# A change to a kernel

A Trainium2 kernel in raw Bass. Each change is traced through the code before it is run; then its result is given, and at the end why.

## The inputs

From the reference program:

~~~python
kernel_name = 'mk_adaln_ffn_d1_seqx_r2_61f93a'
_drawn_inputs = setup_inputs
def setup_inputs(seed: int=0):
    np.random.seed(seed)
    _w = jnp.asarray
    def _rec_inputs():
        import jax
        import jax.numpy as jnp
        _rk = jax.random.key(seed)
        x = -7.109e-05 + 0.9999 * jax.random.normal(jax.random.fold_in(_rk, 1), (8, 512, 2048), jnp.float32)
        _lenS = 512 - jax.random.randint(jax.random.fold_in(_rk, 7), (8,), 0, max(1, 512 // 4) + 1, jnp.int32)
        _lenS2 = 512 - jax.random.randint(jax.random.fold_in(_rk, 8), (8,), 0, max(1, 512 // 4) + 1, jnp.int32)
        itok_B_4_50 = jax.random.randint(jax.random.fold_in(_rk, 11), (8,), 4, 51, jnp.int32)
        return (x, itok_B_4_50)
    x, itok_B_4_50 = _rec_inputs()
    def _L0_cond_setup():
        import jax, jax.numpy as jnp
        import numpy as np
        RANK = 16
        ALPHA = 16.0
        SCALING = ALPHA / RANK
        key = jax.random.key(seed)
        k1, k2, k3, k4 = jax.random.split(key, 4)
        batch, n_tok, d_in, d_out, n_adapters, rank = (8, 1024, 2048, 2048, 64, RANK)
        x = jax.random.normal(k1, (batch, n_tok, d_in), dtype=jnp.float32)
        A = jax.random.normal(k2, (n_adapters, d_out, rank), dtype=jnp.float32) * 0.02
        B = jax.random.normal(k3, (n_adapters, rank, d_in), dtype=jnp.float32)
        adapter_ids = jax.random.randint(k4, (batch,), 0, n_adapters, dtype=jnp.int32)
        return {'x': x, 'A': A, 'B': B, 'adapter_ids': adapter_ids}
    _L0_cond_all = _L0_cond_setup()
    _L0_cond_in = {k: v for k, v in _L0_cond_all.items() if k in ('A', 'B')}
    del _L0_cond_all
    def _L0_ffn_setup():
        import jax, jax.numpy as jnp
        import numpy as np
        BATCH, TOK, DIM, OUT = (4, 1024, 2048, 2048)
        E, R, TOP_K = (8, 16, 2)
        SCALING = 16.0 / R
        key = jax.random.key(seed)
        ks = jax.random.split(key, 6)
        return {'x': jax.random.normal(ks[0], (BATCH, TOK, DIM), dtype=jnp.float32), 'W_base': jax.random.normal(ks[1], (OUT, DIM), dtype=jnp.float32) / np.sqrt(DIM), 'b_base': jax.random.normal(ks[2], (OUT,), dtype=jnp.float32) * 0.01, 'W_gate': jax.random.normal(ks[3], (E, DIM), dtype=jnp.float32) * 0.01, 'A': jax.random.normal(ks[4], (E, R, DIM), dtype=jnp.float32) / np.sqrt(DIM), 'B': jax.random.normal(ks[5], (OUT, OUT // OUT * R * 0 + R), dtype=jnp.float32)[None].repeat(E, 0) * 0.0 + jax.random.normal(ks[5], (E, OUT, R), dtype=jnp.float32) * 0.02}
    _L0_ffn_all = _L0_ffn_setup()
    _L0_ffn_in = {k: v for k, v in _L0_ffn_all.items() if k in ('W_base', 'b_base', 'W_gate', 'A', 'B')}
    del _L0_ffn_all
    return {'x': x, 'itok_B_4_50': itok_B_4_50, 'L0_cond_A': _L0_cond_in['A'], 'L0_cond_B': _L0_cond_in['B'], 'L0_ffn_W_base': _L0_ffn_in['W_base'], 'L0_ffn_b_base': _L0_ffn_in['b_base'], 'L0_ffn_W_gate': _L0_ffn_in['W_gate'], 'L0_ffn_A': _L0_ffn_in['A'], 'L0_ffn_B': _L0_ffn_in['B']}
def setup_inputs(seed=0):
    import zlib
    import numpy as np
    out = dict(_drawn_inputs(seed))
    spreads = {}
    factors = {'L0_ffn_b_base': 8.0}
    for name, (base, spread) in spreads.items():
        noise = np.random.default_rng([zlib.crc32(name.encode()), seed]).standard_normal(out[name].shape)
        drawn = base * np.exp(spread * noise) if base else spread * noise
        out[name] = jnp.asarray(drawn.astype(out[name].dtype))
    for name, factor in factors.items():
        out[name] = (out[name] * factor).astype(out[name].dtype)
    return out
~~~

## The kernel

This version passes the check below.

~~~python
from contextlib import ExitStack
import concourse.bass as bass
from concourse import mybir
F32 = mybir.dt.float32
BF16 = mybir.dt.bfloat16
I32 = mybir.dt.int32
ALU = mybir.AluOpType
ACT = mybir.ActivationFunctionType
AX_X = mybir.AxisListType.X
P = 128
BATCH, TOK, DIM = 8, 512, 2048
RANK = 16
EXPERTS = 8
CH = DIM // P
QUARTERS = 4
QW = DIM // QUARTERS
QC = CH // QUARTERS
STRIPS = 4
SUB = TOK // P
PARTS = 3
HOLD = RANK + EXPERTS
SPREAD = RANK + 2 * EXPERTS
TOP_K = 2
TIE = 2.0 ** -120
EG = EXPERTS * RANK + EXPERTS
QUAD = P // 4
PAIR = 2 * RANK
ROUNDS = BATCH // STRIPS
X_SLOTS = 12
B_SLOTS = 2
Z_SLOTS = 3
WARM_UP = 6
SP_GATHERS, ACT_GATHERS, POOL_GATHERS = (0, 1, 2), (3, 4, 5), (6, 7)
def place(b):
    return 2 * (b % STRIPS) + b // STRIPS
def quarters(b, *which):
    return [(b, q) for q in which]
def chunks(b, first, end):
    return [(b, c) for c in range(first, end)]
STORE_ORDER = (quarters(0, 0, 1, 2) + quarters(1, 0, 1, 2) + quarters(2, 0, 1) + quarters(0, 3) + quarters(1, 3)
               + quarters(2, 2, 3) + [(b, q) for b in range(3, BATCH) for q in range(QUARTERS)])
X_SLOT = {}
X_TURN = {}
for k in range(BATCH * QUARTERS):
    at = divmod(k, QUARTERS)
    X_SLOT[at] = k if k < X_SLOTS else X_SLOT[STORE_ORDER[k - X_SLOTS]]
    X_TURN[at] = 1 if k < X_SLOTS else X_TURN[STORE_ORDER[k - X_SLOTS]] + 1
OUT_ORDER = (chunks(0, 0, 12) + chunks(1, 0, 12) + chunks(2, 0, 8) + chunks(0, 12, 16) + chunks(1, 12, 16)
             + chunks(2, 8, 16) + [(b, c) for b in range(3, BATCH) for c in range(CH)])
OUT_BANK = ([0, 1, 2, 3, 4, 0, 1, 2, 4, 0, 1, 2]
            + [3, 0, 1, 2, 4, 0, 1, 2, 3, 4, 0, 1]
            + [2, 3, 0, 1, 2, 3, 0, 1] + [4, 5, 2, 3] + [0, 1, 4, 5]
            + [4, 5, 0, 1, 2, 3, 4, 5]
            + [0, 1, 2, 3, 4, 5, 0, 1, 2, 3, 4, 5, 0, 1, 2, 3]
            + [4, 5, 0, 1, 4, 5, 0, 1, 2, 3, 4, 5, 0, 1, 2, 3]
            + [(4 + n) % 6 for n in range((BATCH - 5) * CH)])
OUT_NUMBER = {at: n for n, at in enumerate(OUT_ORDER)}
OUT_BEFORE = [max([m for m in range(n) if OUT_BANK[m] == OUT_BANK[n]], default=None) for n in range(BATCH * CH)]
SETS = [(0, 0), (1, 0), (2, 0), (0, 1), (3, 0), (1, 1), (2, 1), (3, 1)]
def adaln_ffn_kernel(nc, xT, ids, A, B, WT, bias, EgT, BeT, fold, spread, block8, rank_desc, ident, out):
    with ExitStack() as ctx:
        def sb(name, shape, dt=F32):
            return ctx.enter_context(nc.sbuf_tensor(name, shape, dt))
        def ps(name):
            return ctx.enter_context(nc.psum_tensor(name, [P, TOK], F32))
        def sem(name):
            return ctx.enter_context(nc.semaphore(name))
        x_sb = sb("x_sb", [P, X_SLOTS, QC, TOK])
        m_sb = sb("m_sb", [P, ROUNDS, QUARTERS, STRIPS, QW])
        w_ring = m_sb[:, 1, :, :, :]
        early = m_sb[:, 0, 2:4, :, :].rearrange("p q s n -> p (q s n)")
        eg_sb = early[:, 0:CH * EG].rearrange("p (c n) -> p c n", c=CH)
        own_at = CH * EG
        ranks_sb = early[:, own_at:own_at + P]
        heads_sb = early[:, own_at + P:own_at + P + BATCH * SPREAD].rearrange("p (b h) -> p b h", b=BATCH)
        ht_at = own_at + P + BATCH * SPREAD
        ht_sb = early[:, ht_at:ht_at + P]
        block8_sb = early[:, ht_at + P:ht_at + 2 * P].rearrange("p (i r) -> p i r", r=RANK)
        desc_at = ht_at + 2 * P
        desc_raw = early[:, desc_at:desc_at + SUB * EXPERTS].rearrange("p (s e) -> p s e", s=SUB)
        lg_at = desc_at + (SUB + 2) * EXPERTS
        spread_sb = early[:, lg_at:lg_at + RANK]
        desc2 = early[:, desc_at + SUB * EXPERTS:desc_at + (SUB + 2) * EXPERTS].rearrange("p (k e) -> p k e", k=2)
        a_raw = m_sb[:, 0, 1, :, :].rearrange("p s n -> p (s n)").rearrange("p (b c r) -> p b c r", b=BATCH, c=CH)
        a_sb = sb("a_sb", [P, CH, BATCH, RANK])
        b_raw = sb("b_raw", [P, B_SLOTS, CH, RANK])
        b_sb = sb("b_sb", [P, B_SLOTS, CH, 2, RANK])
        be_sb = sb("be_sb", [P, DIM])
        g_sb = sb("g_sb", [P, QUARTERS, QW])
        bias_sb = sb("bias_sb", [P, CH])
        ids_sb = sb("ids_sb", [1, BATCH], I32)
        fold_raw = sb("fold_raw", [P, ROUNDS, P], BF16)
        fold_sb = sb("fold_sb", [P, ROUNDS, P])
        mask_sb = sb("mask_sb", [P, 2, RANK])
        hd_sb = sb("hd_sb", [P, BATCH, 2, RANK])
        head_sb = sb("head_sb", [P, BATCH, HOLD])
        desc_sb = sb("desc_sb", [P, STRIPS, EXPERTS])
        ident_sb = sb("ident_sb", [P, P])
        bx_sb = sb("bx_sb", [P, TOK])
        z_sb = sb("z_sb", [P, SUB, EXPERTS, RANK])
        zt_sb = sb("zt_sb", [P, Z_SLOTS, TOK])
        ties = sb("ties", [P, STRIPS, EXPERTS, EXPERTS])
        shift_sb = sb("shift_sb", [P, SUB, EXPERTS])
        exp_sb = sb("exp_sb", [P, SUB, EXPERTS])
        apart = sb("apart", [P, SUB, EXPERTS, EXPERTS])
        goes_first = apart
        ahead = sb("ahead", [P, SUB, EXPERTS, EXPERTS])
        rank_sb = sb("rank_sb", [P, SUB, EXPERTS])
        kept = sb("kept", [P, SUB, EXPERTS])
        route = sb("route", [P, SUB, EXPERTS])
        top = sb("top", [P, SUB])
        total = sb("total", [P, SUB])
        share = sb("share", [P, SUB])
        out_ps = [ps(f"out_ps{i}") for i in range(4)]
        g_ps = [ps(f"g_ps{i}") for i in range(2)]
        bx_ps = ps("bx_ps")
        tok_ps = ps("tok_ps")
        out_bank = out_ps + g_ps
        m_bank = [out_ps] * 4 + [g_ps + [tok_ps, bx_ps]] + [out_ps] * 3
        hl_ps = tok_ps[:, 0:EG]
        h_ps = bx_ps[:, 0:P]
        heads_ps = tok_ps[:, 0:BATCH * SPREAD]
        head_ps = heads_ps.rearrange("p (b h) -> p b h", b=BATCH)
        hold_ps = tok_ps[:, 0:SUB * HOLD].rearrange("p (s h) -> p s h", s=SUB)
        ids_loaded = sem("ids_loaded")
        a_loaded = sem("a_loaded")
        a_pooled = sem("a_pooled")
        be_loaded = sem("be_loaded")
        eg_loaded = sem("eg_loaded")
        consts_loaded = sem("consts_loaded")
        ident_loaded = sem("ident_loaded")
        b_loaded = [sem(f"b_loaded{i}") for i in range(B_SLOTS)]
        b_ready = sem("b_ready")
        a_dve = sem("a_dve")
        a_act = sem("a_act")
        w_loaded = [sem(f"w_loaded{i}") for i in range(QUARTERS)]
        x_loaded = [sem(f"x_loaded{i}") for i in range(X_SLOTS)]
        x_stored = [sem(f"x_stored{i}") for i in range(X_SLOTS)]
        w_used = sem("w_used")
        warm_ready = sem("warm_ready")
        desc_step = sem("desc_step")
        tables_ready = sem("tables_ready")
        own_ready = sem("own_ready")
        hl_done = sem("hl_done")
        ht_ready = sem("ht_ready")
        lg_ready = sem("lg_ready")
        h_done = sem("h_done")
        hd_ready = sem("hd_ready")
        head_done = sem("head_done")
        head_ready = sem("head_ready")
        g_ready = sem("g_ready")
        m_done = sem("m_done")
        m_ready = sem("m_ready")
        bx_done = sem("bx_done")
        bx_ready = sem("bx_ready")
        hold_done = sem("hold_done")
        step = sem("step")
        shifted = sem("shifted")
        exp_ready = sem("exp_ready")
        z_ready = sem("z_ready")
        zt_done = sem("zt_done")
        zt_ready = sem("zt_ready")
        out_done = sem("out_done")
        out_ready = sem("out_ready")
        N_CONSTS = 6
        block = ctx.enter_context(nc.Block())
        def gather_a(eng, b, loaded):
            index = eng.value_load(ids_sb[0:1, b:b + 1], min_val=0, max_val=A.shape[0] - 1)
            p = place(b)
            eng.dma_start(a_raw[:, p:p + 1, :, :], A[bass.ds(index, 1)].rearrange("a p c r -> p a c r")).then_inc(loaded, 16)
        def pack_a(s, copy):
            part = slice(s * QC, (s + 1) * QC)
            return copy(a_sb[:, part, :, :], a_raw[:, :, part, :].rearrange("p b c r -> p c b r"))
        def x_chunk(b, c):
            return x_sb[:, X_SLOT[b, c // QC], c % QC, :]
        @block.sync
        def _(sp):
            sp.dma_start(ids_sb[:, :], ids).then_inc(ids_loaded, 16)
            def load_w(q, s):
                if q > 0:
                    sp.wait_ge(w_used, (q - 1) * QUARTERS + s + 1)
                sp.dma_start(w_ring[:, s, :, :], WT[q, s]).then_inc(w_loaded[s], 16)
            load_w(0, 0)
            sp.wait_ge(ids_loaded, 16)
            for b in SP_GATHERS:
                gather_a(sp, b, a_loaded)
            for s in range(1, QUARTERS):
                load_w(0, s)
            def load_b(b):
                slot = b % B_SLOTS
                index = sp.value_load(ids_sb[0:1, b:b + 1], min_val=0, max_val=B.shape[0] - 1)
                if b >= B_SLOTS:
                    sp.wait_ge(b_ready, b - B_SLOTS + 1)
                sp.dma_start(b_raw[:, slot:slot + 1, :, :], B[bass.ds(index, 1)].rearrange("a p c r -> p a c r")).then_inc(b_loaded[slot], 16)
            def load_x(b, q):
                sp.dma_start(x_sb[:, X_SLOT[b, q], :, :], xT[b, q]).then_inc(x_loaded[X_SLOT[b, q]], 16)
            sp.dma_start(eg_sb, EgT).then_inc(eg_loaded, 16)
            load_w(1, 0)
            sp.dma_start(be_sb[:, :], BeT).then_inc(be_loaded, 16)
            load_w(1, 1)
            load_b(0)
            load_x(0, 0)
            load_w(1, 2)
            load_x(0, 1)
            load_w(1, 3)
            load_x(0, 2)
            load_w(2, 0)
            load_x(0, 3)
            load_w(2, 1)
            load_b(1)
            load_x(1, 0)
            load_w(2, 2)
            load_x(1, 1)
            load_w(2, 3)
            load_x(1, 2)
            load_x(1, 3)
            load_w(3, 0)
            load_b(2)
            load_x(2, 0)
            load_w(3, 1)
            load_x(2, 1)
            load_w(3, 2)
            load_x(2, 2)
            load_w(3, 3)
            load_x(2, 3)
            stores = [0] * X_SLOTS
            def store(b, q, pieces=(QC,)):
                slot = X_SLOT[b, q]
                c = 0
                for n in pieces:
                    sp.wait_ge(out_ready, OUT_NUMBER[b, q * QC + c + n - 1] + 1)
                    sp.dma_start(out[b, q, :, c:c + n, :], x_sb[:, slot, c:c + n, :]).then_inc(x_stored[slot], 16)
                    c += n
                    stores[slot] += 1
            def refill(k):
                slot = X_SLOT[STORE_ORDER[k]]
                b, q = divmod(k + X_SLOTS, QUARTERS)
                sp.wait_ge(x_stored[slot], 16 * X_TURN[STORE_ORDER[k]])
                if q == 0:
                    load_b(b)
                load_x(b, q)
            REFILLS = BATCH * QUARTERS - X_SLOTS
            for k, (b, q) in enumerate(STORE_ORDER):
                if k == BATCH * QUARTERS - 1:
                    store(b, q, (QC // 2,) + (1,) * (QC // 2))
                elif b >= BATCH - 2:
                    store(b, q, (QC // 2,) * 2)
                else:
                    store(b, q)
                if 0 < k <= REFILLS:
                    refill(k - 1)
            for slot in range(X_SLOTS):
                sp.wait_ge(x_stored[slot], 16 * stores[slot])
        @block.gpsimd
        def _(pool):
            pool.wait_ge(ids_loaded, 16)
            for b in POOL_GATHERS:
                gather_a(pool, b, a_pooled)
            pool.wait_ge(consts_loaded, 16 * N_CONSTS)
            pool.tensor_copy(fold_sb[:, :, :], fold_raw[:, :, :]).then_inc(tables_ready, 1)
            for k in range(2):
                pool.tensor_copy(desc2[:, k, :], desc_raw[:, 0, :]).then_inc(desc_step, 1)
            pool.wait_ge(desc_step, 2)
            doubled = desc2.rearrange("p k e -> p (k e)")
            for s in range(STRIPS):
                pool.tensor_copy(desc_sb[:, s, :], doubled[:, EXPERTS - 2 * s:2 * EXPERTS - 2 * s]).then_inc(desc_step, 1)
            for b in range(BATCH):
                slot = b % B_SLOTS
                pool.wait_ge(b_loaded[slot], 16 * (b // B_SLOTS + 1))
                if b >= B_SLOTS:
                    pool.wait_ge(bx_done, b - B_SLOTS + 1)
                pool.tensor_copy(b_sb[:, slot, :, :, :], b_raw[:, slot, :, :].unsqueeze(2).to_broadcast([P, CH, 2, RANK])).then_inc(b_ready, 1)
        @block.scalar
        def _(act):
            act.wait_ge(ids_loaded, 16)
            for b in ACT_GATHERS:
                gather_a(act, b, a_loaded)
            act.dma_start(ident_sb[:, :], ident).then_inc(ident_loaded, 16)
            act.dma_start(bias_sb[:, :], bias).then_inc(consts_loaded, 16)
            act.dma_start(fold_raw[0:PARTS * QUAD, :, :], fold).then_inc(consts_loaded, 16)
            act.dma_start(fold_raw[PARTS * QUAD:P, :, :], fold[0:QUAD]).then_inc(consts_loaded, 16)
            act.dma_start(block8_sb, block8).then_inc(consts_loaded, 16)
            act.dma_start(desc_raw, rank_desc).then_inc(consts_loaded, 16)
            act.dma_start(spread_sb, spread).then_inc(consts_loaded, 16)
            act.wait_ge(a_loaded, 16 * (BATCH - len(POOL_GATHERS)))
            act.wait_ge(a_pooled, 16 * len(POOL_GATHERS))
            for s in (1, 3):
                pack_a(s, lambda o, i: act.activation(o, i, ACT.Copy)).then_inc(a_act, 1)
            def copy_g(q):
                act.wait_ge(w_used, (q + 1) * QUARTERS)
                act.activation(g_sb[:, q, :], g_ps[q % 2][:, :], ACT.Copy).then_inc(g_ready, 1)
            def copy_m(q, g):
                n = SETS.index((q, g))
                act.wait_ge(m_done, n + 1)
                for s in range(STRIPS):
                    act.activation(m_sb[:, g, q, s, :], m_bank[n][s][:, :], ACT.Copy).then_inc(m_ready, 1)
            def copy_bx(b):
                act.wait_ge(bx_done, b + 1)
                if b > 0:
                    act.wait_ge(hold_done, b)
                act.activation(bx_sb[:, :], bx_ps[:, :], ACT.Copy).then_inc(bx_ready, 1)
            def exp(b):
                act.wait_ge(shifted, b + 1)
                act.activation(exp_sb[:, :, :], shift_sb[:, :, :], ACT.Exp).then_inc(exp_ready, 1)
            def copy_zt(b):
                act.wait_ge(zt_done, b + 1)
                act.activation(zt_sb[:, b % Z_SLOTS, :], bx_ps[:, :], ACT.Copy).then_inc(zt_ready, 1)
            copy_g(0)
            copy_m(0, 0)
            copy_g(1)
            copy_m(1, 0)
            copy_bx(0)
            exp(0)
            copy_g(2)
            copy_zt(0)
            copy_bx(1)
            copy_m(2, 0)
            exp(1)
            copy_zt(1)
            copy_bx(2)
            copy_m(0, 1)
            exp(2)
            copy_zt(2)
            copy_g(3)
            copy_m(3, 0)
            copy_bx(3)
            copy_m(1, 1)
            exp(3)
            copy_zt(3)
            copy_bx(4)
            copy_m(2, 1)
            exp(4)
            copy_zt(4)
            copy_bx(5)
            copy_m(3, 1)
            exp(5)
            copy_zt(5)
            for b in range(6, BATCH):
                copy_bx(b)
                exp(b)
                copy_zt(b)
        @block.vector
        def _(dve):
            for t in range(SUB):
                dve.memset(z_sb[:, t, :, :], 0.0).then_inc(warm_ready, 1)
            dve.wait_ge(a_loaded, 16 * (BATCH - len(POOL_GATHERS)))
            dve.wait_ge(a_pooled, 16 * len(POOL_GATHERS))
            for s in (0, 2):
                pack_a(s, dve.tensor_copy).then_inc(a_dve, 1)
            dve.wait_ge(consts_loaded, 16 * N_CONSTS)
            dve.tensor_scalar(ranks_sb.rearrange("p (k r) -> p k r", r=RANK), spread_sb.unsqueeze(1).to_broadcast([P, P // RANK, RANK]),
                              2.0, None, ALU.mult).then_inc(own_ready, 1)
            dve.tensor_tensor(heads_sb[:, :, 0:RANK], spread_sb.unsqueeze(1).to_broadcast([P, BATCH, RANK]), block8_sb, ALU.mult).then_inc(
                own_ready, 1)
            dve.tensor_reduce(mask_sb[:, :, :], block8_sb.rearrange("p (i e) r -> p e r i", e=2), AX_X, ALU.add).then_inc(
                tables_ready, 1)
            pairs = [P, STRIPS, EXPERTS, EXPERTS]
            dve.wait_ge(desc_step, 2 + STRIPS)
            dve.tensor_tensor(goes_first[:, :, :, :], desc_sb[:, :, :].unsqueeze(2).to_broadcast(pairs),
                              desc_sb[:, :, :].unsqueeze(3).to_broadcast(pairs), ALU.is_gt).then_inc(desc_step, 1)
            dve.wait_ge(desc_step, 3 + STRIPS)
            dve.tensor_scalar(ties[:, :, :, :], goes_first[:, :, :, :], -TIE, None, ALU.mult).then_inc(tables_ready, 1)
            dve.wait_ge(hl_done, 1)
            dve.tensor_copy(ht_sb, hl_ps[:, 0:P]).then_inc(ht_ready, 1)
            gates = [P, BATCH, EXPERTS]
            for k in range(2):
                at = RANK + k * EXPERTS
                dve.scalar_tensor_tensor(out=heads_sb[:, :, at:at + EXPERTS], in0=hl_ps[:, P:EG].unsqueeze(1).to_broadcast(gates), scalar=0.5,
                                         in1=block8_sb[:, :, 0:1].to_broadcast(gates), op0=ALU.mult, op1=ALU.mult).then_inc(lg_ready, 1)
            dve.wait_ge(h_done, 1)
            dve.wait_ge(tables_ready, 2)
            dve.tensor_tensor(hd_sb[:, :, :, :],
                              h_ps.rearrange("p (b r) -> p b r", b=BATCH).unsqueeze(2).to_broadcast([P, BATCH, 2, RANK]),
                              mask_sb[:, :, :].unsqueeze(1).to_broadcast([P, BATCH, 2, RANK]), ALU.mult).then_inc(hd_ready, 1)
            dve.wait_ge(head_done, 1)
            dve.tensor_copy(head_sb[:, :, 0:RANK], head_ps[:, :, 0:RANK]).then_inc(head_ready, 1)
            turned = RANK + EXPERTS
            stride = ROUNDS * SPREAD - 2
            by_strip = tok_ps[:, turned:turned + STRIPS * stride].rearrange("p (s k) -> p s k", s=STRIPS)
            head_by_strip = head_sb[:, :, :].rearrange("p (s g) h -> p s g h", g=ROUNDS)
            for g in range(ROUNDS):
                at = g * SPREAD
                dve.tensor_copy(head_by_strip[:, :, g, RANK:HOLD], by_strip[:, :, at:at + EXPERTS]).then_inc(head_ready, 1)
            def wide(x):
                return x.unsqueeze(2).to_broadcast([P, SUB, EXPERTS])
            N_STEPS = 8
            def routing(b):
                count = [0]
                def then(ins):
                    count[0] += 1
                    ins.then_inc(step, 1)
                    dve.wait_ge(step, b * N_STEPS + count[0])
                dve.wait_ge(hold_done, b + 1)
                logits = hold_ps[:, :, RANK:HOLD]
                square = [P, SUB, EXPERTS, EXPERTS]
                then(dve.tensor_reduce(top[:, :], logits, AX_X, ALU.max))
                dve.tensor_tensor(shift_sb[:, :, :], logits, wide(top[:, :]), ALU.subtract).then_inc(shifted, 1)
                dve.wait_ge(shifted, b + 1)
                then(dve.tensor_tensor(apart[:, :, :, :], shift_sb[:, :, :].unsqueeze(2).to_broadcast(square),
                                       shift_sb[:, :, :].unsqueeze(3).to_broadcast(square), ALU.subtract))
                then(dve.tensor_tensor(ahead[:, :, :, :], apart[:, :, :, :],
                                       ties[:, b % STRIPS, :, :].unsqueeze(1).to_broadcast(square), ALU.is_gt))
                then(dve.tensor_reduce(rank_sb[:, :, :], ahead[:, :, :, :], AX_X, ALU.add))
                dve.wait_ge(exp_ready, b + 1)
                then(dve.scalar_tensor_tensor(out=kept[:, :, :], in0=rank_sb[:, :, :], scalar=float(TOP_K), in1=exp_sb[:, :, :],
                                              op0=ALU.is_lt, op1=ALU.mult))
                then(dve.tensor_reduce(total[:, :], kept[:, :, :], AX_X, ALU.add))
                then(dve.reciprocal(share[:, :], total[:, :]))
                then(dve.tensor_tensor(route[:, :, :], kept[:, :, :], wide(share[:, :]), ALU.mult))
                assert count[0] == N_STEPS
                if b > 0:
                    dve.wait_ge(zt_done, b)
                for t in range(SUB):
                    dve.tensor_tensor(z_sb[:, t, :, :],
                                      hold_ps[:, t, 0:RANK].unsqueeze(1).to_broadcast([P, EXPERTS, RANK]),
                                      route[:, t, :].unsqueeze(2).to_broadcast([P, EXPERTS, RANK]), ALU.mult).then_inc(z_ready, 1)
            def finish(b, first, end):
                for c in range(first, end):
                    n = OUT_NUMBER[b, c]
                    dve.wait_ge(out_done, n + 1)
                    x = x_chunk(b, c)
                    dve.scalar_tensor_tensor(out=x, in0=out_bank[OUT_BANK[n]][:, :], scalar=bias_sb[:, c:c + 1], in1=x,
                                             op0=ALU.add, op1=ALU.add).then_inc(out_ready, 1)
            dve.wait_ge(tables_ready, 3)
            routing(0)
            finish(0, 0, 8)
            routing(1)
            finish(0, 8, 12)
            finish(1, 0, 4)
            routing(2)
            finish(1, 4, 12)
            finish(2, 0, 8)
            finish(0, 12, 16)
            finish(1, 12, 16)
            routing(3)
            finish(2, 8, 16)
            for b in range(3, BATCH - 1):
                first = 4 if b < 5 else 5
                finish(b, 0, first)
                routing(b + 1)
                finish(b, first, CH)
            finish(BATCH - 1, 0, CH)
        @block.tensor
        def _(pe):
            pe.wait_ge(warm_ready, SUB)
            warm = z_sb[:, :, :, :].rearrange("p t e r -> p (t e r)")
            for n in range(WARM_UP):
                pe.matmul(out_ps[0][:, :], warm[:, 0:P], warm, start=True, stop=True)
            def multiply_w(q, s):
                if q >= 2 and s == 0:
                    pe.wait_ge(g_ready, q - 1)
                pe.wait_ge(w_loaded[s], 16 * (q + 1))
                if q == 0:
                    pe.wait_ge(a_act if s % 2 else a_dve, s // 2 + 1)
                for i in range(QC):
                    c = s * QC + i
                    mm = pe.matmul(g_ps[q % 2][:, :], a_sb[:, c, :, :].rearrange("p b r -> p (b r)"), w_ring[:, s, i, :], start=(c == 0), stop=(c == CH - 1))
                mm.then_inc(w_used, 1)
            def multiply_m(q, g):
                n = SETS.index((q, g))
                pe.wait_ge(g_ready, q + 1)
                part = slice(q * QW, (q + 1) * QW)
                for s in range(STRIPS):
                    rows = slice(s * QUAD, (s + 1) * QUAD)
                    pe.matmul(m_bank[n][s][:, :], fold_sb[rows, g, :], g_sb[rows, q, :], start=True, stop=False)
                for s in range(STRIPS):
                    for i in range(STRIPS):
                        rows = slice(i * QUAD, (i + 1) * QUAD)
                        j = (i + s) % STRIPS
                        mm = pe.matmul(m_bank[n][s][j * QUAD:(j + 1) * QUAD, :],
                                       hd_sb[rows, ROUNDS * s + g, :, :].rearrange("p e r -> p (e r)"), be_sb[rows, part],
                                       start=False, stop=True)
                mm.then_inc(m_done, 1)
            def multiply_b(b):
                for q in range(QUARTERS):
                    pe.wait_ge(x_loaded[X_SLOT[b, q]], 16 * X_TURN[b, q])
                pe.wait_ge(b_ready, b + 1)
                if b > 0:
                    pe.wait_ge(zt_ready, b)
                for c in range(CH):
                    j = c % STRIPS
                    pair = b_sb[:, b % B_SLOTS, c, :, :].rearrange("p k r -> p (k r)")
                    mm = pe.matmul(bx_ps[QUAD * j:QUAD * (j + 1), :], pair, x_chunk(b, c), start=(c < STRIPS), stop=(c >= CH - STRIPS))
                mm.then_inc(bx_done, 1)
            def multiply_head(b):
                pe.wait_ge(bx_ready, b + 1)
                if b > 0:
                    pe.wait_ge(z_ready, SUB * b)
                for t in range(SUB):
                    mm = pe.matmul(hold_ps[:, t, :], bx_sb[:, t * P:(t + 1) * P], head_sb[:, place(b), :], start=True, stop=True)
                mm.then_inc(hold_done, 1)
            def turn_z(b):
                for t in range(SUB):
                    pe.wait_ge(z_ready, b * SUB + t + 1)
                    mm = pe.transpose(bx_ps[:, t * P:(t + 1) * P], z_sb[:, t, :, :].rearrange("p e r -> p (e r)"), ident_sb[:, :])
                mm.then_inc(zt_done, 1)
            def outputs_left(b, c):
                pe.wait_ge(out_ready, OUT_NUMBER[b, c] + 1)
            def set_copied(q, g, strips=STRIPS):
                pe.wait_ge(m_ready, STRIPS * SETS.index((q, g)) + strips)
            def multiply_out(b, first, end):
                for c in range(first, end):
                    n = OUT_NUMBER[b, c]
                    if c == 0:
                        pe.wait_ge(zt_ready, b + 1)
                    if OUT_BEFORE[n] is not None:
                        pe.wait_ge(out_ready, OUT_BEFORE[n] + 1)
                    pe.matmul(out_bank[OUT_BANK[n]][:, :], m_sb[:, b // STRIPS, c // QC, b % STRIPS, (c % QC) * P:(c % QC + 1) * P],
                              zt_sb[:, b % Z_SLOTS, :], start=True, stop=True).then_inc(out_done, 1)
            def multiply_out_behind(q, g, b, first):
                for k in range(STRIPS):
                    assert OUT_BANK[OUT_NUMBER[b, first + k]] == k
                    set_copied(q, g, k + 1)
                    multiply_out(b, first + k, first + k + 1)
            for s in range(QUARTERS):
                multiply_w(0, s)
            multiply_w(1, 0)
            pe.wait_ge(eg_loaded, 16)
            for c in range(CH):
                mm = pe.matmul(hl_ps, a_sb[:, c, :, :].rearrange("p b r -> p (b r)"), eg_sb[:, c, :], start=(c == 0), stop=(c == CH - 1))
            mm.then_inc(hl_done, 1)
            multiply_w(1, 1)
            pe.wait_ge(ht_ready, 1)
            pe.wait_ge(ident_loaded, 16)
            pe.transpose(h_ps, ht_sb, ident_sb[:, :]).then_inc(h_done, 1)
            pe.wait_ge(own_ready, 2)
            pe.wait_ge(lg_ready, 2)
            pe.matmul(heads_ps, ranks_sb, heads_sb.rearrange("p b h -> p (b h)"), start=True, stop=True).then_inc(head_done, 1)
            multiply_w(1, 2)
            pe.wait_ge(be_loaded, 16)
            pe.wait_ge(hd_ready, 1)
            multiply_m(0, 0)
            multiply_w(1, 3)
            multiply_w(2, 0)
            set_copied(0, 0)
            multiply_m(1, 0)
            multiply_w(2, 1)
            multiply_b(0)
            multiply_w(2, 2)
            pe.wait_ge(head_ready, 1 + ROUNDS)
            multiply_head(0)
            multiply_w(2, 3)
            turn_z(0)
            multiply_w(3, 0)
            set_copied(1, 0)
            multiply_out(0, 0, 4)
            pe.wait_ge(g_ready, 3)
            multiply_out(0, 4, 8)
            multiply_b(1)
            outputs_left(0, 7)
            multiply_m(2, 0)
            multiply_head(1)
            multiply_w(3, 1)
            set_copied(2, 0)
            multiply_out(0, 8, 12)
            turn_z(1)
            multiply_w(3, 2)
            multiply_out(1, 0, 4)
            multiply_b(2)
            outputs_left(1, 3)
            multiply_m(0, 1)
            multiply_head(2)
            multiply_out(1, 4, 5)
            multiply_out_behind(0, 1, 1, 5)
            multiply_out(1, 9, 12)
            turn_z(2)
            multiply_w(3, 3)
            multiply_out(2, 0, 4)
            outputs_left(1, 9)
            pe.wait_ge(z_ready, 3 * SUB)
            pe.wait_ge(zt_ready, 3)
            multiply_m(3, 0)
            multiply_out(2, 4, 8)
            set_copied(3, 0)
            multiply_out(0, 12, 16)
            multiply_out(1, 12, 16)
            multiply_b(3)
            outputs_left(1, 13)
            multiply_m(1, 1)
            multiply_head(3)
            multiply_out(2, 8, 10)
            multiply_out_behind(1, 1, 2, 10)
            turn_z(3)
            multiply_out(2, 14, 16)
            for b in (3, 4):
                multiply_out(b, 0, 4)
                multiply_b(b + 1)
                outputs_left(b, 3)
                multiply_m(b - 1, 1)
                multiply_head(b + 1)
                multiply_out(b, 4, 6)
                multiply_out_behind(b - 1, 1, b, 6)
                multiply_out(b, 10, 13)
                turn_z(b + 1)
                multiply_out(b, 13, 16)
            for b in range(5, BATCH - 1):
                multiply_out(b, 0, 4)
                multiply_b(b + 1)
                multiply_out(b, 4, 5)
                multiply_head(b + 1)
                multiply_out(b, 5, 13)
                turn_z(b + 1)
                multiply_out(b, 13, 16)
            multiply_out(BATCH - 1, 0, CH)
def kernel(x, itok_B_4_50, L0_cond_A, L0_cond_B, L0_ffn_W_base, L0_ffn_b_base, L0_ffn_W_gate, L0_ffn_A, L0_ffn_B):
    import ml_dtypes
    import numpy as np
    import concourse.bacc as bacc
    from concourse.bass_utils import run_bass_kernel_spmd
    def lay(a):
        return np.ascontiguousarray(a)
    x, W = np.asarray(x), np.asarray(L0_ffn_W_base)
    eye, rank_eye = np.eye(P, dtype=np.float32), np.eye(RANK, dtype=np.float32)
    arrays = {
        "xT": lay(x.reshape(BATCH, TOK, QUARTERS, QC, P).transpose(0, 2, 4, 3, 1)),
        "ids": lay(np.asarray(itok_B_4_50).reshape(1, BATCH)),
        "A": lay(np.asarray(L0_cond_A).reshape(-1, P, CH, RANK)),
        "B": lay(np.asarray(L0_cond_B).reshape(-1, RANK, CH, P).transpose(0, 3, 2, 1)),
        "WT": lay(W.reshape(QUARTERS, QW, P, QUARTERS, QC).transpose(0, 3, 2, 4, 1)),
        "bias": lay(np.asarray(L0_ffn_b_base).reshape(CH, P).T),
        "EgT": lay(np.concatenate([np.asarray(L0_ffn_A).reshape(EXPERTS * RANK, P, CH),
                                   np.asarray(L0_ffn_W_gate).reshape(EXPERTS, P, CH)]).transpose(1, 2, 0)),
        "BeT": lay(np.asarray(L0_ffn_B).transpose(0, 2, 1).reshape(EXPERTS * RANK, DIM)),
        "fold": lay(np.tile(np.eye(QUAD, dtype=np.float32).reshape(QUAD, ROUNDS, 1, RANK), (PARTS, 1, EXPERTS, 1)).reshape(
            PARTS * QUAD, ROUNDS, P).astype(ml_dtypes.bfloat16)),
        "spread": lay(np.tile(rank_eye * 0.5, (BATCH, 1))),
        "block8": lay(np.kron(np.eye(EXPERTS, dtype=np.float32), np.ones((RANK, RANK), np.float32)).reshape(P, EXPERTS, RANK)),
        "rank_desc": lay(np.broadcast_to(np.arange(EXPERTS, 0, -1, dtype=np.float32), (P, SUB, EXPERTS))),
        "ident": eye,
    }
    nc = bacc.Bacc("TRN2", target_bir_lowering=False, num_devices=1)
    args = [nc.dram_tensor(name, a.shape, mybir.dt.from_np(a.dtype), kind="ExternalInput").ap()
            for name, a in arrays.items()]
    out = nc.dram_tensor("out", (BATCH, QUARTERS, P, QC, TOK), F32, kind="ExternalOutput").ap()
    adaln_ffn_kernel(nc, *args, out)
    r = run_bass_kernel_spmd(nc, [arrays], core_ids=[0])
    got = r.results[0]["out"].reshape(BATCH, QUARTERS, P, QC, TOK)
    return lay(got.transpose(0, 4, 1, 3, 2).reshape(BATCH, TOK, DIM))
~~~

## The check

Each version is built for the chip and then run in the instruction-level simulator with its race detector on. The run must end, and the outputs must be finite and agree with the reference within bounds. A version can fail by a data race, a semaphore race, a deadlock, NaN or inf, wrong values, a read of memory that it has not written, or a refusal by the build. The simulator fills memory that was never written with NaN and refuses most reads of bytes that still belong to an earlier tile.

## Change 1, to the kernel above

~~~diff
--- before.py
+++ after.py
@@ -29,7 +29,8 @@
 X_SLOTS = 12
 B_SLOTS = 2
 Z_SLOTS = 3
-WARM_UP = 6
+SP_STORES = 4
+WARM_UP = 9
 SP_GATHERS, ACT_GATHERS, POOL_GATHERS = (0, 1, 2), (3, 4, 5), (6, 7)
 def place(b):
     return 2 * (b % STRIPS) + b // STRIPS
@@ -86,6 +87,7 @@
         b_raw = sb("b_raw", [P, B_SLOTS, CH, RANK])
         b_sb = sb("b_sb", [P, B_SLOTS, CH, 2, RANK])
         be_sb = sb("be_sb", [P, DIM])
+        warm_act = sb("warm_act", [P, 1])
         g_sb = sb("g_sb", [P, QUARTERS, QW])
         bias_sb = sb("bias_sb", [P, CH])
         ids_sb = sb("ids_sb", [1, BATCH], I32)
@@ -136,6 +138,7 @@
         w_loaded = [sem(f"w_loaded{i}") for i in range(QUARTERS)]
         x_loaded = [sem(f"x_loaded{i}") for i in range(X_SLOTS)]
         x_stored = [sem(f"x_stored{i}") for i in range(X_SLOTS)]
+        last_stored = sem("last_stored")
         w_used = sem("w_used")
         warm_ready = sem("warm_ready")
         desc_step = sem("desc_step")
@@ -164,12 +167,15 @@
         out_ready = sem("out_ready")
         N_CONSTS = 6
         block = ctx.enter_context(nc.Block())
-        def gather_a(eng, b, loaded):
-            index = eng.value_load(ids_sb[0:1, b:b + 1], min_val=0, max_val=A.shape[0] - 1)
+        def load_ids(eng, batches):
+            _, values = nc.values_load_multi_w_load_instructions(ids_sb[0:1, batches[0]:batches[-1] + 1], engines=[eng.engine],
+                                                                 min_val=0, max_val=A.shape[0] - 1)
+            return zip(batches, values)
+        def gather_a(eng, b, index, loaded):
             p = place(b)
             eng.dma_start(a_raw[:, p:p + 1, :, :], A[bass.ds(index, 1)].rearrange("a p c r -> p a c r")).then_inc(loaded, 16)
-        def pack_a(s, copy):
-            part = slice(s * QC, (s + 1) * QC)
+        def pack_a(first, end, copy):
+            part = slice(first, end)
             return copy(a_sb[:, part, :, :], a_raw[:, :, part, :].rearrange("p b c r -> p c b r"))
         def x_chunk(b, c):
             return x_sb[:, X_SLOT[b, c // QC], c % QC, :]
@@ -182,8 +188,9 @@
                 sp.dma_start(w_ring[:, s, :, :], WT[q, s]).then_inc(w_loaded[s], 16)
             load_w(0, 0)
             sp.wait_ge(ids_loaded, 16)
-            for b in SP_GATHERS:
-                gather_a(sp, b, a_loaded)
+            for b, index in load_ids(sp, SP_GATHERS):
+                gather_a(sp, b, index, a_loaded)
+            sp.wait_ge(a_loaded, 16 * 2)
             for s in range(1, QUARTERS):
                 load_w(0, s)
             def load_b(b):
@@ -223,15 +230,6 @@
             load_x(2, 2)
             load_w(3, 3)
             load_x(2, 3)
-            stores = [0] * X_SLOTS
-            def store(b, q, pieces=(QC,)):
-                slot = X_SLOT[b, q]
-                c = 0
-                for n in pieces:
-                    sp.wait_ge(out_ready, OUT_NUMBER[b, q * QC + c + n - 1] + 1)
-                    sp.dma_start(out[b, q, :, c:c + n, :], x_sb[:, slot, c:c + n, :]).then_inc(x_stored[slot], 16)
-                    c += n
-                    stores[slot] += 1
             def refill(k):
                 slot = X_SLOT[STORE_ORDER[k]]
                 b, q = divmod(k + X_SLOTS, QUARTERS)
@@ -240,22 +238,23 @@
                     load_b(b)
                 load_x(b, q)
             REFILLS = BATCH * QUARTERS - X_SLOTS
-            for k, (b, q) in enumerate(STORE_ORDER):
-                if k == BATCH * QUARTERS - 1:
-                    store(b, q, (QC // 2,) + (1,) * (QC // 2))
-                elif b >= BATCH - 2:
-                    store(b, q, (QC // 2,) * 2)
-                else:
-                    store(b, q)
-                if 0 < k <= REFILLS:
-                    refill(k - 1)
-            for slot in range(X_SLOTS):
-                sp.wait_ge(x_stored[slot], 16 * stores[slot])
+            for k in range(REFILLS):
+                refill(k)
+            pieces = 0
+            for k, (b, q) in enumerate(STORE_ORDER[-SP_STORES:]):
+                last = k == SP_STORES - 1
+                c = 0
+                for n in (QC // 2,) + (1,) * (QC // 2) if last else (QC // 2,) * 2:
+                    sp.wait_ge(out_ready, OUT_NUMBER[b, q * QC + c + n - 1] + 1)
+                    sp.dma_start(out[b, q, :, c:c + n, :], x_sb[:, X_SLOT[b, q], c:c + n, :]).then_inc(last_stored, 16)
+                    c += n
+                    pieces += 1
+            sp.wait_ge(last_stored, 16 * pieces)
         @block.gpsimd
         def _(pool):
             pool.wait_ge(ids_loaded, 16)
-            for b in POOL_GATHERS:
-                gather_a(pool, b, a_pooled)
+            for b, index in load_ids(pool, POOL_GATHERS):
+                gather_a(pool, b, index, a_pooled)
             pool.wait_ge(consts_loaded, 16 * N_CONSTS)
             pool.tensor_copy(fold_sb[:, :, :], fold_raw[:, :, :]).then_inc(tables_ready, 1)
             for k in range(2):
@@ -264,28 +263,42 @@
             doubled = desc2.rearrange("p k e -> p (k e)")
             for s in range(STRIPS):
                 pool.tensor_copy(desc_sb[:, s, :], doubled[:, EXPERTS - 2 * s:2 * EXPERTS - 2 * s]).then_inc(desc_step, 1)
-            for b in range(BATCH):
+            def double_b(b):
                 slot = b % B_SLOTS
                 pool.wait_ge(b_loaded[slot], 16 * (b // B_SLOTS + 1))
                 if b >= B_SLOTS:
                     pool.wait_ge(bx_done, b - B_SLOTS + 1)
                 pool.tensor_copy(b_sb[:, slot, :, :, :], b_raw[:, slot, :, :].unsqueeze(2).to_broadcast([P, CH, 2, RANK])).then_inc(b_ready, 1)
+            for b in range(B_SLOTS + 1):
+                double_b(b)
+            stores = [0] * X_SLOTS
+            for k, (b, q) in enumerate(STORE_ORDER[:-SP_STORES]):
+                if k % QUARTERS == 0 and B_SLOTS < k // QUARTERS + 2 < BATCH:
+                    double_b(k // QUARTERS + 2)
+                slot = X_SLOT[b, q]
+                pool.wait_ge(out_ready, OUT_NUMBER[b, (q + 1) * QC - 1] + 1)
+                pool.dma_start(out[b, q], x_sb[:, slot, :, :]).then_inc(x_stored[slot], 16)
+                stores[slot] += 1
+            for slot in range(X_SLOTS):
+                pool.wait_ge(x_stored[slot], 16 * stores[slot])
         @block.scalar
         def _(act):
             act.wait_ge(ids_loaded, 16)
-            for b in ACT_GATHERS:
-                gather_a(act, b, a_loaded)
-            act.dma_start(ident_sb[:, :], ident).then_inc(ident_loaded, 16)
-            act.dma_start(bias_sb[:, :], bias).then_inc(consts_loaded, 16)
-            act.dma_start(fold_raw[0:PARTS * QUAD, :, :], fold).then_inc(consts_loaded, 16)
-            act.dma_start(fold_raw[PARTS * QUAD:P, :, :], fold[0:QUAD]).then_inc(consts_loaded, 16)
-            act.dma_start(block8_sb, block8).then_inc(consts_loaded, 16)
-            act.dma_start(desc_raw, rank_desc).then_inc(consts_loaded, 16)
-            act.dma_start(spread_sb, spread).then_inc(consts_loaded, 16)
+            for b, index in load_ids(act, ACT_GATHERS):
+                gather_a(act, b, index, a_loaded)
+            act.wait_ge(warm_ready, 1)
+            act.activation(warm_act[:, :], z_sb[:, 0, 0, 0:1], ACT.Copy)
             act.wait_ge(a_loaded, 16 * (BATCH - len(POOL_GATHERS)))
             act.wait_ge(a_pooled, 16 * len(POOL_GATHERS))
             for s in (1, 3):
-                pack_a(s, lambda o, i: act.activation(o, i, ACT.Copy)).then_inc(a_act, 1)
+                pack_a(s * QC, (s + 1) * QC, lambda o, i: act.activation(o, i, ACT.Copy)).then_inc(a_act, 1)
+            act.dma_start(spread_sb, spread).then_inc(consts_loaded, 16)
+            act.dma_start(block8_sb, block8).then_inc(consts_loaded, 16)
+            act.dma_start(ident_sb[:, :], ident).then_inc(ident_loaded, 16)
+            act.dma_start(desc_raw, rank_desc).then_inc(consts_loaded, 16)
+            act.dma_start(fold_raw[0:PARTS * QUAD, :, :], fold).then_inc(consts_loaded, 16)
+            act.dma_start(fold_raw[PARTS * QUAD:P, :, :], fold[0:QUAD]).then_inc(consts_loaded, 16)
+            act.dma_start(bias_sb[:, :], bias).then_inc(consts_loaded, 16)
             def copy_g(q):
                 act.wait_ge(w_used, (q + 1) * QUARTERS)
                 act.activation(g_sb[:, q, :], g_ps[q % 2][:, :], ACT.Copy).then_inc(g_ready, 1)
@@ -345,8 +358,9 @@
                 dve.memset(z_sb[:, t, :, :], 0.0).then_inc(warm_ready, 1)
             dve.wait_ge(a_loaded, 16 * (BATCH - len(POOL_GATHERS)))
             dve.wait_ge(a_pooled, 16 * len(POOL_GATHERS))
-            for s in (0, 2):
-                pack_a(s, dve.tensor_copy).then_inc(a_dve, 1)
+            pack_a(0, 1, dve.tensor_copy).then_inc(a_dve, 1)
+            pack_a(1, QC, dve.tensor_copy).then_inc(a_dve, 1)
+            pack_a(2 * QC, 3 * QC, dve.tensor_copy).then_inc(a_dve, 1)
             dve.wait_ge(consts_loaded, 16 * N_CONSTS)
             dve.tensor_scalar(ranks_sb.rearrange("p (k r) -> p k r", r=RANK), spread_sb.unsqueeze(1).to_broadcast([P, P // RANK, RANK]),
                               2.0, None, ALU.mult).then_inc(own_ready, 1)
@@ -450,10 +464,14 @@
                 if q >= 2 and s == 0:
                     pe.wait_ge(g_ready, q - 1)
                 pe.wait_ge(w_loaded[s], 16 * (q + 1))
-                if q == 0:
-                    pe.wait_ge(a_act if s % 2 else a_dve, s // 2 + 1)
+                if q == 0 and s % 2:
+                    pe.wait_ge(a_act, s // 2 + 1)
+                elif q == 0:
+                    pe.wait_ge(a_dve, 3 if s else 1)
                 for i in range(QC):
                     c = s * QC + i
+                    if q == 0 and c == 1:
+                        pe.wait_ge(a_dve, 2)
                     mm = pe.matmul(g_ps[q % 2][:, :], a_sb[:, c, :, :].rearrange("p b r -> p (b r)"), w_ring[:, s, i, :], start=(c == 0), stop=(c == CH - 1))
                 mm.then_inc(w_used, 1)
             def multiply_m(q, g):
~~~

### Trace

1. Hunks in order.
- Constants: `SP_STORES = 4` is new and `WARM_UP` goes 6 to 9 (matmuls into `out_ps[0]`).
- SBUF gains `warm_act [P, 1]`; semaphores gain `last_stored`.
- `load_ids` loads indices by `values_load_multi_w_load_instructions`; `gather_a` takes the index; `pack_a` takes a chunk range.
- SP: gathers use `load_ids`, then new `sp.wait_ge(a_loaded, 16 * 2)`. Its stores shrink to the last four quarters, on `last_stored`, after twenty refills in a row.
- Pool: `double_b` is interleaved with 28 whole-quarter stores on `x_stored`.
- ACT: a dummy activation reads `z_sb`; constant loads move behind the packs.
- DVE: packing of chunks 0 to 3 is split, so `a_dve` reaches 3; PE waits follow.

2. Does `warm_act` fit? The large rows are `x_sb` 98304, `m_sb` 65536, `a_sb` 8192, `b_raw` 2048, `b_sb` 4096, `be_sb` 8192, `g_sb` 8192: 194560 bytes. Then bias and ids (padded to 32) 96, folds 1536, mask 128, hd 1024, head 768, desc 128, ident 512, bx 2048, z 2048, zt 6144, ties 1024, shift and exp 256, apart and ahead 2048, rank, kept and route 384: 212704. The three 16-byte rows, at 32 each, make 212800. With 32 for `warm_act` the sum is 212832. The Trainium skill's SBUF page gives about 208 KiB usable, 212992. It fits.

3. Index loads. SP takes ids 0:3, ACT 3:6, Pool 6:8, so three, three and two values zip with the batches. Each engine waits `ids_loaded` 16 first. The helper's body is not printed; the bounds are the old ones. Nothing visible refuses it.

4. The new SP wait. Which increments can meet `sp.wait_ge(a_loaded, 16 * 2)`? SP issues `A` gathers for batches 0, 1, 2, each `.then_inc(loaded, 16)` on `a_loaded`. ACT, released by the same `ids_loaded`, issues batches 3, 4, 5 on the same `a_loaded`. Six DMAs, total 96, from two issuing engines, with no wait between them. Value 32 can come from batches 0 and 1, from 3 and 4, from 0 and 3, or from partial counts of several DMAs.

5. Is there a line that orders them? ACT has only `act.wait_ge(ids_loaded, 16)` before its gathers. SP has nothing between its own three. The Trainium skill's DMA page says that completion is not FIFO per issuing engine, and warns that two in-flight DMAs on one semaphore let a threshold pass early. So the set of increments that satisfies 32 is undetermined on every schedule. Elsewhere `a_loaded` is awaited only at `16 * (BATCH - len(POOL_GATHERS))` = 96, its full total, which any order meets only when all have arrived. The new partial threshold has no such property.

6. Does that wait guard data? After it SP issues `load_w(0, 1)` to `load_w(0, 3)` into `w_ring`, which is `m_sb[:, 1]`, while `a_raw` is `m_sb[:, 0, 1]`. No bytes depend on it; it only delays the loads. No wrong values and no hang follow, since 96 is always reached. The ambiguity itself remains: a wait that different increments can meet.

7. Packs. DVE increments `a_dve` at chunk 0, chunks 1 to 3 and chunks 8 to 11. PE waits 1 before c=0, 2 before c=1, 3 for s=2; ACT supplies chunks 4 to 7 (`a_act` 1) and 12 to 15 (`a_act` 2). The five ranges cover all sixteen chunks. The `hl_ps` matmuls follow all of `multiply_w(0, s)`. Covered.

8. Dummy activation: ACT waits `warm_ready` 1, met by the first DVE memset, which writes `z_sb[:, 0]`. It reads one element there and writes `warm_act`, read by nobody. The next write of `z_sb[:, 0]` is in `routing(0)` after `exp_ready` 1, which ACT posts much later in its FIFO. Ordered.

9. Moved constant loads. All six still add 16 to `consts_loaded`, and Pool and DVE wait 96. `ident_loaded` is separate, awaited at 16. ACT's packs before them need only `a_loaded` and `a_pooled`, so no cycle. The targets in `early` are `m_sb[:, 0, 2:4]`, whose overwriting by `copy_m(2, 0)` comes after PE consumed their results and far behind both waits.

10. Pool order against SP refills. Pool doubles 0, 1, 2, then at k=4, 8, 12, 16, 20 doubles 3, 4, 5, 6, 7. For b=3: SP's refill(0) waits store 0, already issued by Pool, then `load_b(3)` waits `b_ready` 2, given. Pool also waits `bx_done` 2, from `multiply_b(1)`, which needs only initial loads. Middle trip, k=12, b=5: refill(8) needs store 8, earlier on Pool, and `b_ready` 4, given at k=4; `bx_done` 4 comes from `multiply_b(3)`. Last, k=20, b=7: refill(16) needs store 16 and `b_ready` 6, given at k=16; `bx_done` 6 comes from `multiply_b(5)`. No cycle appears.

11. Can PE starve meanwhile? `multiply_b(3)` needs `x` from refills 0 to 3, so stores 0 to 3, chunks of batches 0 and 1 finished before it. `multiply_b(7)` needs refills 16 to 19, stores of batch 4, while PE already issued batch 6 chunks 0 to 3. Progress holds.

12. Stores. Each Pool store waits for the last chunk's `out_ready` from in-order DVE, and each refill waits `16 * X_TURN`, with one store per turn and slot. Later stores in a slot need the refilled data, so these partial waits are unambiguous, unlike the one in step 4. SP's four final quarters give 2+2+2+3 = 9 pieces; `last_stored` is awaited once, at 144, the whole total. Pool waits each slot's complete count.

13. Warm-up: three more matmuls with start and stop into `out_ps[0]` on PE's own queue; no reader until `multiply_m(0, 0)` writes it anew.

14. Weighing. Arithmetic, space, refills and packs hold. The one fault is at the start of SP's stream: a threshold of 32 on a semaphore that six concurrent DMAs of two queues raise. It is present on every schedule and met before any output. The forecast is a semaphore race; the doubt is whether the detector objects to a wait that guards no data.

Verdict before the run: it fails with a semaphore race (chance of passing: 30 in 100).

### Result

The version failed with a semaphore race.

~~~text
SemaphoreRace: SP (I-99) waits for semaphore $101 a_loaded >= 32, which can be met by Activation (I-483) (incremented it to 16), SP (I-87) (incremented it to 32) and also by Activation (I-493) (incremented it to 80), SP (I-97) (incremented it to 96): on hardware the wait may pass after either.
~~~

## Trying a fix

Steps 4 and 5 found it: SP (I-99) waits for `a_loaded` >= 32, reachable through Activation (I-483) and SP (I-87), or Activation (I-493) and SP (I-97). The wait needs the total, 96, as the packs use; that needs no new semaphore.

~~~diff
--- before.py
+++ after.py
@@ -191,5 +191,5 @@
             for b, index in load_ids(sp, SP_GATHERS):
                 gather_a(sp, b, index, a_loaded)
-            sp.wait_ge(a_loaded, 16 * 2)
+            sp.wait_ge(a_loaded, 16 * (BATCH - len(POOL_GATHERS)))
             for s in range(1, QUARTERS):
                 load_w(0, s)
~~~

At 96 all six increments of `a_loaded` are counted, so no other set can meet the wait, and the weight loads still stand behind gathers. ACT issues its three gathers after `ids_loaded` alone, so no cycle arises. Space and counts stay. The run stopped early, so a later fault could be hidden in the moved stores; steps 10 to 12, with their per-slot turns and nine final pieces, hold on recount. Chance of passing: 89 in 100.

The patched version passed the check.

The patched version passed, which confirms that waiting for all six gathers removes the race and that no other fault hid behind it; it was not run on a chip. The patch cures the ambiguity but adds more order than the change asked for: `load_w(0, 1)` to `load_w(0, 3)` now wait for six gathers instead of two's worth of count, giving up their overlap with the later ones. No hunk was tested alone.

## Why change 1 failed

The deciding rule, for a `>=` wait that counts increments of DMAs: an increment that the wait does not count must be ordered after the wait or after the increments that it does count. The DMA page of the Trainium skill gives the ground: where two DMAs in flight share one semaphore, early completions of the later one can fill the count that a wait takes for the earlier one. Before the change `a_loaded` was awaited only at its full total.

The code suggests that only the checker objects: readers of the gathered data waited for the full total, so early passage would change only timing. A chip was not run.

The trace in hindsight. The forecast before the run was right. Steps 4 and 5 decided it, and step 6 correctly found that the wait guards no data.

Step 10 is false in "`b_ready` 6, given at k=16". Value 6 comes from `double_b(5)`, which Pool issues at k=12; k=16 issues `double_b(6)`, value 7. The absence of a cycle stands, and the patched version ran to its end. The recount before the fix, which said that steps 10 to 12 hold, missed this.

Step 9 names the wrong copy. `own_at` is 2176 and one quarter of `m_sb[:, 0]` holds 2048 elements, so the constants loaded into `early` lie in `m_sb[:, 0, 3]`. `copy_m(3, 0)` overwrites them, not `copy_m(2, 0)`; it comes later on ACT, so the step's conclusion stands.

Step 3 left the helper `values_load_multi_w_load_instructions` open because its body is not printed; the build accepted it, since simulation reached the race. The same run settles step 2's question, as `warm_act` fits. Step 14's doubt, whether the detector objects to a wait that guards no data, is settled: it does.

To carry over. When a change adds a wait below the full total that counts increments of DMAs, on a semaphore that several DMAs or engines raise, check that every increment the wait does not count is ordered after the wait or after the increments that it counts, even if the wait protects no data.
